# Two-layer pairwise field-interaction network with a three-layer MLP over gathered embeddings

A Trainium2 kernel in raw Bass, and a series of changes to it. Each change is traced through the code, then its result is given.

The kernel handles 1024 rows as 8 tiles of 128, and each tile as 4 chunks of 4 embedding columns; `run` unrolls the first and last steps and puts the middle ones in a loop of 6 iterations. GpSimd gathers 39 embedding fields into `emb`, VectorE splits them into three bf16 parts, and TensorE transposes the parts and spreads rows with 0/1 matrices into PSUM. VectorE forms the pairwise products in `zf` and `zj`, TensorE contracts them with `w1` and `w2` into `l1_acc` and `l2_acc`, ScalarE applies bias and Relu, and the sync queue replicates `x1` into `x1r` by DMA. VectorE sums over the embedding columns into `p1` and `p2`, and TensorE and ScalarE run the MLP of a finished tile during the first step of the next tile. Counting semaphores alone order the engines: after the setup waits, each threshold is a running count over chunks, tiles or layers, and `mlp_mm`, `mlp_act` and `y_free` start with credits.

## The inputs

The reference program's inputs, by name, type and shape:

~~~text
dense_ctx: float32 [1024, 16]
ids: int32 [1024, 39]
tbl_0: float32 [1000, 16]
tbl_1: float32 [12500, 16]
tbl_2: float32 [1250, 16]
tbl_3: float32 [12500, 16]
tbl_4: float32 [12500, 16]
tbl_5: float32 [125000, 16]
tbl_6: float32 [1250, 16]
tbl_7: float32 [1000, 16]
tbl_8: float32 [1000, 16]
tbl_9: float32 [1250, 16]
tbl_10: float32 [12500, 16]
tbl_11: float32 [1000, 16]
tbl_12: float32 [125000, 16]
tbl_13: float32 [1000, 16]
tbl_14: float32 [12500, 16]
tbl_15: float32 [1000, 16]
tbl_16: float32 [12500, 16]
tbl_17: float32 [12500, 16]
tbl_18: float32 [12500, 16]
tbl_19: float32 [1000, 16]
tbl_20: float32 [125000, 16]
tbl_21: float32 [1250, 16]
tbl_22: float32 [12500, 16]
tbl_23: float32 [12500, 16]
tbl_24: float32 [125000, 16]
tbl_25: float32 [1250, 16]
tbl_26: float32 [12500, 16]
tbl_27: float32 [12500, 16]
tbl_28: float32 [125000, 16]
tbl_29: float32 [125000, 16]
tbl_30: float32 [12500, 16]
tbl_31: float32 [1000, 16]
tbl_32: float32 [1250, 16]
tbl_33: float32 [1250, 16]
tbl_34: float32 [12500, 16]
tbl_35: float32 [12500, 16]
tbl_36: float32 [12500, 16]
tbl_37: float32 [1250, 16]
tbl_38: float32 [12500, 16]
W_top1: float32 [272, 512]
b_top1: float32 [512]
W_top2: float32 [512, 256]
b_top2: float32 [256]
W_top3: float32 [256, 1]
L0_rec_W1: float32 [128, 39, 39]
L0_rec_b1: float32 [128]
L0_rec_W2: float32 [128, 128, 39]
L0_rec_b2: float32 [128]
~~~

## The kernel

This version passes the check below.

~~~python
from contextlib import ExitStack
import numpy as np
import concourse.bass as bass
from concourse import mybir
F32 = mybir.dt.float32
F32R = mybir.dt.float32r
BF16 = mybir.dt.bfloat16
I32 = mybir.dt.int32
ALU = mybir.AluOpType
ACT = mybir.ActivationFunctionType
AX = mybir.AxisListType
P = 128
B, M, D = 1024, 39, 16
S = 128
NCTX, N1, N2 = 16, 512, 256
DC = 4
CH = DC * P
TILES = B // P
CPT = D // DC
CHUNKS = TILES * CPT
PARTS = 3
KP = 3
NF = 7
NK = M // 2 + 1
ML, HL = 4, 32
NG = S // HL
NJ = 10
NSPREAD = 1 + NF + NJ
F_ROWS = [M * min(KP, NK - KP * t) for t in range(NF)]
J_ROWS = [HL * min(ML, M - ML * j) for j in range(NJ)]
WHOLE, BY_DVE, BY_POOL = "whole", "dve", "pool"
F_MODE = [[WHOLE] * NF] * CPT
J_MODE = [[WHOLE] * NJ] * CPT
SEQ = [("T", 0), ("J", 0), ("A", 0), ("F", 0), ("J", 1), ("F", 1), ("J", 2), ("F", 2),
       ("J", 3), ("F", 3), ("J", 4), ("F", 4), ("J", 5), ("F", 5), ("J", 6), ("F", 6),
       ("X1", 0), ("J", 7), ("J", 8), ("J", 9), ("X2", 0)]
NS = len(SEQ)
MLP_AT = {7: 1, 11: 2, 15: 3}
SPREAD_AHEAD = 4
SUB_LAG = 2
X_LAG = 2
ACC_LAG = 3
GATHER_SHARE = {3: range(0, 11), 0: range(11, 22), 1: range(22, 33), 2: range(33, 39)}
PARTS_AT = 14
Z_RING, H_RING = 4, 2
def spread_matrices():
    sel = np.zeros((PARTS * M, NSPREAD, P), np.float32)
    for part in range(PARTS):
        for k in range(KP):
            for h in range(M):
                sel[part * M + h, 0, k * M + h] = 1.0
                for t in range(NF):
                    if KP * t + k < NK:
                        sel[part * M + (h + KP * t + k) % M, 1 + t, k * M + h] = 1.0
        for j in range(NJ):
            for m in range(ML):
                if ML * j + m < M:
                    sel[part * M + ML * j + m, 1 + NF + j, m * HL:(m + 1) * HL] = 1.0
    return sel
def pair_weights(w1):
    w1 = np.asarray(w1)
    ahead = np.zeros((P, NF, S), w1.dtype)
    back = np.zeros((P, NF, S), w1.dtype)
    for t in range(NF):
        for k in range(KP * t, min(KP * t + KP, NK)):
            for h in range(M):
                p = (k - KP * t) * M + h
                ahead[p, t] = w1[:, h, (h + k) % M]
                if k:
                    back[p, t] = w1[:, (h + k) % M, h]
    return ahead, back
def cross_weights(w2):
    w2 = np.asarray(w2)
    out = np.zeros((ML, HL, NJ, NG, S), w2.dtype)
    for j in range(NJ):
        for m in range(ML):
            if ML * j + m < M:
                out[m, :, j] = w2[:, :, ML * j + m].T.reshape(NG, HL, S).transpose(1, 0, 2)
    return out.reshape(P, NJ, NG, S)
def build(nc, dram, tables, out):
    f_split = any(m != WHOLE for row in F_MODE for m in row)
    j_split = any(m != WHOLE for row in J_MODE for m in row)
    with ExitStack() as ctx:
        def sb(name, shape, dt=F32):
            return ctx.enter_context(nc.sbuf_tensor(name, shape, dt))
        def ps(name, shape, dt=F32):
            return ctx.enter_context(nc.psum_tensor(name, shape, dt))
        def sem(name):
            return ctx.enter_context(nc.semaphore(name))
        w2 = sb("w2", [P, NJ, NG, S])
        w2h = sb("w2h", [P, NJ, NG, S], F32R) if j_split else None
        w2l = sb("w2l", [P, NJ, NG, S], F32R) if j_split else None
        w1 = sb("w1", [P, NF, S])
        w1h = sb("w1h", [P, NF, S], F32R) if f_split else None
        w1l = sb("w1l", [P, NF, S], F32R) if f_split else None
        spread = sb("spread", [P, NSPREAD, P], BF16)
        wt1 = sb("wt1", [P, 3, N1])
        wt2 = sb("wt2", [P, N1 // P, N2])
        wt3 = sb("wt3", [P, N2 // P])
        bias1 = sb("bias1", [P, 1])
        bias2 = sb("bias2", [P, 1])
        biast1 = sb("biast1", [P, N1 // P])
        biast2 = sb("biast2", [P, N2 // P])
        ident = sb("ident", [P, P], BF16)
        ctx_t = sb("ctx_t", [P, P])
        idx = sb("idx", [P, M], I32)
        emb = sb("emb", [P, M * D])
        rest = sb("rest", [P, M * D])
        embp = sb("embp", [P, PARTS, M * D], BF16)
        e_t = sb("e_t", [P, 2, CH], BF16)
        a_sb = sb("a_sb", [P, 2, CH])
        zf = sb("zf", [P, Z_RING, CH])
        zfh = sb("zfh", [P, H_RING, CH], F32R) if f_split else None
        zfl = sb("zfl", [P, H_RING, CH], F32R) if f_split else None
        zj = sb("zj", [P, Z_RING, NG, CH])
        zjh = sb("zjh", [P, H_RING, NG, CH], F32R) if j_split else None
        zjl = sb("zjl", [P, H_RING, NG, CH], F32R) if j_split else None
        x1 = sb("x1", [P, 2, CH])
        x1r = sb("x1r", [P, 2, NG, CH])
        x2 = sb("x2", [P, 2, CH])
        acc1 = sb("acc1", [P, CH])
        acc2 = sb("acc2", [P, CH])
        p1 = sb("p1", [P, P])
        p2 = sb("p2", [P, P])
        h1 = sb("h1", [P, N1 // P, P])
        h2 = sb("h2", [P, N2 // P, P])
        y = sb("y", [P, 1])
        w1_back = zj[:, 0, :, :].rearrange("p g n -> p (g n)")[:, 0:NF * S]
        spread_f = zj[:, 1:3, :, :].rearrange("p r g n -> p (r g n)")[0:PARTS * M, 0:NSPREAD * P]
        ident_f = x1[:, 0, 0:P]
        bank_f = ps("bank_f", [P, 2, CH])
        bank_j = ps("bank_j", [P, 2, CH])
        l1_acc = ps("l1_acc", [P, CH])
        l2_acc = ps("l2_acc", [P, 2, CH])
        misc = ps("misc", [P, CH])
        misc_t = misc[:, :].bitcast(BF16)
        in_w2, in_w1, in_small = sem("in_w2"), sem("in_w1"), sem("in_small")
        in_spread, in_ident = sem("in_spread"), sem("in_ident")
        in_idx, in_ctx, in_emb = sem("in_idx"), sem("in_ctx"), sem("in_emb")
        gather_begun, out_done = sem("gather_begun"), sem("out_done")
        spread_ready, w1_summed = sem("spread_ready"), sem("w1_summed")
        w_rounded, w_ready = sem("w_rounded"), sem("w_ready")
        parts_step, parts_done = sem("parts_step"), sem("parts_done")
        transposed, et_ready = sem("transposed"), sem("et_ready")
        f_spread, j_spread, a_copied = sem("f_spread"), sem("j_spread"), sem("a_copied")
        f_made, j_made = sem("f_made"), sem("j_made")
        f_rounded, j_rounded = sem("f_rounded"), sem("j_rounded")
        f_sub = {BY_DVE: sem("f_sub_dve"), BY_POOL: sem("f_sub_pool")}
        j_sub = {BY_DVE: sem("j_sub_dve"), BY_POOL: sem("j_sub_pool")}
        f_used, j_used = sem("f_used"), sem("j_used")
        x1_done, x2_done, x1_spread = sem("x1_done"), sem("x2_done"), sem("x1_spread")
        acc1_done, acc2_done = sem("acc1_done"), sem("acc2_done")
        p1_done, p2_done = sem("p1_done"), sem("p2_done")
        mlp_mm, mlp_act, y_free = sem("mlp_mm"), sem("mlp_act"), sem("y_free")
        def upto(i, q, per_chunk, t=0):
            return i * (CPT * per_chunk) + (q * per_chunk + t)
        def mlp_upto(tile, layer):
            return (tile + 1) * 3 + layer
        def split_upto(modes, kinds, i, q, t):
            n = len(modes[0])
            row = [m in kinds for r in modes for m in r]
            k = q * n + t
            while k < 0:
                i, k = i - 1, k + CPT * n
            while k > CPT * n:
                i, k = i + 1, k - CPT * n
            return i * sum(row) + sum(row[:k])
        def wait(eng, s, value):
            if isinstance(value, int) and value <= 0:
                return
            eng.wait_ge(s, value)
        class Work:
            def __init__(self, modes, made, rounded, sub, used, z, zh, zl):
                self.modes, self.n = modes, len(modes[0])
                self.made, self.rounded, self.sub, self.used = made, rounded, sub, used
                self.z, self.zh, self.zl = z, zh, zl
            def mode(self, q, t):
                k = (q * self.n + t) % (CPT * self.n)
                return self.modes[k // self.n][k % self.n]
            def slot(self, q, t, ring):
                return (q * self.n + t) % ring
            def z_free(self, eng, i, q, t):
                u = t - Z_RING
                mode = self.mode(q, u)
                if mode == WHOLE:
                    wait(eng, self.used, upto(i, q, self.n, u + 1))
                else:
                    wait(eng, self.rounded, split_upto(self.modes, (BY_DVE, BY_POOL), i, q, u + 1))
                    wait(eng, self.sub[mode], split_upto(self.modes, (mode,), i, q, u + 1))
            def part_free(self, eng, i, q, t):
                wait(eng, self.used, upto(i, q, self.n, t - H_RING + 1))
        F = Work(F_MODE, f_made, f_rounded, f_sub, f_used, zf, zfh, zfl)
        J = Work(J_MODE, j_made, j_rounded, j_sub, j_used, zj, zjh, zjl)
        def has(kind, c):
            if c is None:
                return True
            return 0 <= c < CHUNKS if kind in ("J", "X2") else 0 <= c + 1 < CHUNKS
        def item(i, q, c, k):
            dq = k // NS
            kind, t = SEQ[k % NS]
            if not has(kind, None if c is None else c + dq):
                return None
            q += dq
            return kind, t, i, q if kind in ("J", "X2") else q + 1
        LOOP_TILES = TILES - 2
        def run(eng, step):
            step(0, -1, -1)
            step(0, 0, 0)
            step(0, 1, 1)
            with eng.Fori(0, LOOP_TILES) as i:
                for q in range(2, CPT + 2):
                    step(i, q, None)
            for c in range(CPT * LOOP_TILES + 2, CHUNKS + 1):
                step(c // CPT, c % CPT, c)
        def norm(i, q):
            return i + q // CPT, q % CPT
        block = ctx.enter_context(nc.Block())
        @block.sync
        def _(sp):
            sp.sem_inc(mlp_mm, 3)
            sp.sem_inc(mlp_act, 3)
            sp.sem_inc(y_free, 1)
            sp.dma_start(idx[:, :], dram["ids"][0:P, :]).then_inc(in_idx, 16)
            sp.dma_start(spread_f, dram["spread"]).then_inc(in_spread, 16)
            sp.dma_start(ident_f, dram["ident"]).then_inc(in_ident, 16)
            sp.dma_start(w1[:, :, :], dram["w1_ahead"]).then_inc(in_w1, 16)
            sp.dma_start(w1_back, dram["w1_back"].rearrange("p t s -> p (t s)")).then_inc(in_w1, 16)
            sp.dma_start(w2[:, :, :, :], dram["w2"]).then_inc(in_w2, 16)
            sp.dma_start(wt1[:, 0:2, :], dram["W_top1"][0:2 * S, :].rearrange("(k p) n -> p k n", p=P)
                         ).then_inc(in_small, 16)
            sp.dma_start(wt1[0:NCTX, 2, :], dram["W_top1"][2 * S:, :]).then_inc(in_small, 16)
            sp.dma_start(wt2[:, :, :], dram["W_top2"].rearrange("(k p) n -> p k n", p=P)).then_inc(in_small, 16)
            for dst, name in ((wt3, "W_top3"), (bias1, "b1"), (bias2, "b2"), (biast1, "b_top1"),
                              (biast2, "b_top2")):
                sp.dma_start(dst[:, :], dram[name]).then_inc(in_small, 16)
            def step(i, q, c):
                tile, cq = norm(i, q)
                if cq == CPT - 1 and (c is None or tile + 2 < TILES):
                    rows = bass.ds((tile + 2) * P, P)
                    wait(sp, in_emb, (tile + 2) * (16 * M))
                    sp.dma_start(idx[:, :], dram["ids"][rows, :]).then_inc(in_idx, 16)
                if cq == 0 and (c is None or c > 0):
                    store(tile - 1)
                for k in range(NS):
                    it = item(i, q, c, k - X_LAG)
                    if it and it[0] == "X1":
                        spread_x1(it[2], it[3])
            def spread_x1(i, q):
                s = q % 2
                wait(sp, x1_done, upto(i, q, 1, 1))
                for r in range(ML):
                    for g in range(NG):
                        sp.dma_start(x1r[HL * r:HL * (r + 1), s, g, :], x1[HL * g:HL * (g + 1), s, :]
                                     ).then_inc(x1_spread, 16)
            def store(tile):
                row = tile * P
                sp.wait_ge(mlp_mm, mlp_upto(tile, 0))
                sp.dma_start(ctx_t[0:NCTX, :], dram["ctx_t"][:, bass.ds(row, P)]).then_inc(in_ctx, 16)
                sp.wait_ge(mlp_act, mlp_upto(tile, 3))
                sp.dma_start(out[bass.ds(row, P), :], y[:, :]).then_inc(out_done, 16)
                sp.wait_ge(out_done, (tile + 1) * 16)
                sp.sem_inc(y_free, 1)
            run(sp, step)
            sp.wait_ge(out_done, 16 * TILES)
        @block.gpsimd
        def _(pool):
            def gather(tile, fields):
                for f in fields:
                    if f == 0:
                        wait(pool, parts_done, tile)
                        pool.wait_ge(in_idx, (tile + 1) * 16)
                        pool.sem_inc(gather_begun, 1)
                    nc.gpsimd.indirect_dma_start(
                        out=emb[:, f * D:(f + 1) * D], out_offset=None, in_=tables[f],
                        in_offset=bass.IndirectOffsetOnAxis(ap=idx[:, f:f + 1], axis=0),
                    ).then_inc(in_emb, 16)
            def subtract(w, t, i, q):
                if w.mode(q, t) != BY_POOL:
                    return
                w.part_free(pool, i, q, t)
                pool.wait_ge(w.rounded, split_upto(w.modes, (BY_DVE, BY_POOL), i, q, t + 1))
                zs, hs = w.slot(q, t, Z_RING), w.slot(q, t, H_RING)
                nc.gpsimd.tensor_tensor(w.zl[:, hs], w.z[:, zs], w.zh[:, hs].bitcast(F32),
                                        ALU.subtract).then_inc(w.sub[BY_POOL], 1)
            def step(i, q, c):
                tile, cq = norm(i, q)
                tile += 2 if cq == CPT - 1 else 1
                fields = list(GATHER_SHARE[cq]) if c is None or tile < TILES else []
                for k in range(NS):
                    if fields and k % 2 == 0:
                        gather(tile, [fields.pop(0)])
                    it = item(i, q, c, k - SUB_LAG)
                    if it and it[0] in "FJ":
                        subtract(F if it[0] == "F" else J, it[1], it[2], it[3])
            gather(0, range(M))
            run(pool, step)
        @block.scalar
        def _(act):
            act.wait_ge(in_ident, 16)
            nc.scalar.copy(ident[:, :], ident_f).then_inc(spread_ready, 1)
            act.wait_ge(in_spread, 16)
            nc.scalar.copy(spread[0:PARTS * M, :, :].rearrange("p u n -> p (u n)"), spread_f
                           ).then_inc(spread_ready, 1)
            if f_split:
                act.wait_ge(w1_summed, 1)
                nc.scalar.copy(w1h[:, :, :], w1[:, :, :]).then_inc(w_rounded, 1)
            if j_split:
                act.wait_ge(in_w2, 16)
                nc.scalar.copy(w2h[:, :, :, :], w2[:, :, :, :]).then_inc(w_rounded, 1)
            act.wait_ge(in_small, 16 * 8)
            def copy_transposed(i, q):
                act.wait_ge(transposed, upto(i, q, 1, 1))
                wait(act, j_spread, upto(i, q - 1, NJ))
                nc.scalar.copy(e_t[0:PARTS * M, q % 2, :], misc_t[0:PARTS * M, 0:CH]).then_inc(et_ready, 1)
            def copy_a(i, q):
                act.wait_ge(f_spread, upto(i, q, 1 + NF, 1))
                wait(act, f_made, upto(i, q - 1, NF))
                nc.scalar.copy(a_sb[:, q % 2, :], bank_f[:, 0, :]).then_inc(a_copied, 1)
            def round_z(w, t, i, q):
                if w.mode(q, t) == WHOLE:
                    return
                w.part_free(act, i, q, t)
                act.wait_ge(w.made, upto(i, q, w.n, t + 1))
                nc.scalar.copy(w.zh[:, w.slot(q, t, H_RING)], w.z[:, w.slot(q, t, Z_RING)]
                               ).then_inc(w.rounded, 1)
            def end_layer1(i, q):
                act.wait_ge(f_used, upto(i, q, NF, NF))
                wait(act, x1_spread, upto(i, q - 1, 16 * ML * NG))
                wait(act, acc1_done, upto(i, q - 1, 1))
                wait(act, j_made, upto(i, q - 1, NJ))
                nc.scalar.activation(x1[:, q % 2, :], l1_acc[:, :], ACT.Relu, bias=bias1[:, 0:1]
                                     ).then_inc(x1_done, 1)
            def end_layer2(i, q):
                act.wait_ge(j_used, upto(i, q, NJ, NJ))
                wait(act, acc2_done, upto(i, q - 1, 1))
                nc.scalar.activation(x2[:, q % 2, :], l2_acc[:, q % 2, :], ACT.Relu, bias=bias2[:, 0:1]
                                     ).then_inc(x2_done, 1)
            def mlp(tile, layer):
                act.wait_ge(mlp_mm, mlp_upto(tile, layer))
                if layer == 3:
                    act.wait_ge(y_free, tile + 1)
                    nc.scalar.copy(y[:, :], misc[:, 0:1]).then_inc(mlp_act, 1)
                    return
                dst, bias, n = ((h1, biast1, N1), (h2, biast2, N2))[layer - 1]
                for k in range(n // P):
                    last = nc.scalar.activation(dst[:, k, :], misc[:, k * P:(k + 1) * P], ACT.Relu,
                                                bias=bias[:, k:k + 1])
                last.then_inc(mlp_act, 1)
            def step(i, q, c):
                tile, cq = norm(i, q)
                for k in range(NS):
                    it = item(i, q, c, k)
                    if it and it[0] == "T":
                        copy_transposed(it[2], it[3])
                    if it and it[0] == "A":
                        copy_a(it[2], it[3])
                    if it and it[0] in "FJ":
                        round_z(F if it[0] == "F" else J, it[1], it[2], it[3])
                    it = item(i, q, c, k - X_LAG)
                    if it and it[0] == "X1":
                        end_layer1(it[2], it[3])
                    if it and it[0] == "X2":
                        end_layer2(it[2], it[3])
                    if cq == 0 and (c is None or c > 0) and k in MLP_AT:
                        mlp(tile - 1, MLP_AT[k])
            run(act, step)
        @block.vector
        def _(dve):
            dve.wait_ge(in_w1, 32)
            nc.vector.tensor_tensor(w1[:, :, :].rearrange("p t s -> p (t s)"),
                                    w1[:, :, :].rearrange("p t s -> p (t s)"), w1_back,
                                    ALU.add).then_inc(w1_summed, 1)
            if f_split:
                dve.wait_ge(w1_summed, 1)
                dve.wait_ge(w_rounded, 1)
                nc.vector.tensor_tensor(w1l[:, :, :], w1[:, :, :], w1h[:, :, :].bitcast(F32),
                                        ALU.subtract).then_inc(w_ready, 1)
            if j_split:
                dve.wait_ge(w_rounded, 1 + f_split)
                nc.vector.tensor_tensor(w2l[:, :, :, :], w2[:, :, :, :], w2h[:, :, :, :].bitcast(F32),
                                        ALU.subtract).then_inc(w_ready, 1)
            dve.wait_ge(w1_summed, 1)
            dve.wait_ge(spread_ready, 2)
            def make_parts(tile):
                dve.wait_ge(in_emb, (tile + 1) * (16 * M))
                wait(dve, transposed, tile * CPT)
                nc.vector.tensor_copy(embp[:, 0, :], emb[:, :]).then_inc(parts_step, 1)
                dve.wait_ge(parts_step, tile * 3 + 1)
                nc.vector.tensor_tensor(rest[:, :], emb[:, :], embp[:, 0, :], ALU.subtract
                                        ).then_inc(parts_step, 1)
                dve.wait_ge(parts_step, tile * 3 + 2)
                nc.vector.tensor_copy(embp[:, 1, :], rest[:, :]).then_inc(parts_step, 1)
                dve.wait_ge(parts_step, tile * 3 + 3)
                nc.vector.tensor_tensor(embp[:, 2, :], rest[:, :], embp[:, 1, :], ALU.subtract
                                        ).then_inc(parts_done, 1)
            def make_f(t, i, q):
                dve.wait_ge(f_spread, upto(i, q, 1 + NF, t + 2))
                if t == 0:
                    dve.wait_ge(a_copied, upto(i, q, 1, 1))
                F.z_free(dve, i, q, t)
                nc.vector.tensor_tensor(zf[:, F.slot(q, t, Z_RING), :], a_sb[:, q % 2, :],
                                        bank_f[:, (t + 1) % 2, :], ALU.mult).then_inc(f_made, 1)
            def make_j(t, i, q):
                dve.wait_ge(j_spread, upto(i, q, NJ, t + 1))
                if t == 0:
                    dve.wait_ge(x1_spread, upto(i, q, 16 * ML * NG, 16 * ML * NG))
                J.z_free(dve, i, q, t)
                e_row = bank_j[:, t % 2:t % 2 + 1, :].broadcast_to([P, NG, CH])
                nc.vector.tensor_tensor(zj[:, J.slot(q, t, Z_RING)], x1r[:, q % 2], e_row,
                                        ALU.mult).then_inc(j_made, 1)
            def subtract(w, t, i, q):
                if w.mode(q, t) != BY_DVE:
                    return
                w.part_free(dve, i, q, t)
                dve.wait_ge(w.rounded, split_upto(w.modes, (BY_DVE, BY_POOL), i, q, t + 1))
                zs, hs = w.slot(q, t, Z_RING), w.slot(q, t, H_RING)
                nc.vector.tensor_tensor(w.zl[:, hs], w.z[:, zs], w.zh[:, hs].bitcast(F32),
                                        ALU.subtract).then_inc(w.sub[BY_DVE], 1)
            def sum_d(i, q, x, x_done, acc, acc_done, p, p_done):
                tile, cq = norm(i, q)
                dve.wait_ge(x_done, upto(i, q, 1, 1))
                if cq == 0:
                    wait(dve, p_done, tile)
                    nc.vector.tensor_copy(acc[:, :], x[:, q % 2, :]).then_inc(acc_done, 1)
                    return
                dve.wait_ge(acc_done, upto(i, q, 1))
                nc.vector.tensor_tensor(acc[:, :], acc[:, :], x[:, q % 2, :], ALU.add).then_inc(acc_done, 1)
                if cq == CPT - 1:
                    dve.wait_ge(acc_done, upto(i, q, 1, 1))
                    dve.wait_ge(mlp_mm, mlp_upto(tile, 0))
                    nc.vector.tensor_reduce(p[:, :], acc[:, :].rearrange("p (d b) -> p b d", d=DC),
                                            AX.X, ALU.add).then_inc(p_done, 1)
            def step(i, q, c):
                tile, cq = norm(i, q)
                if c == -1:
                    make_parts(0)
                for k in range(NS):
                    it = item(i, q, c, k)
                    if it and it[0] == "F":
                        make_f(it[1], it[2], it[3])
                    if it and it[0] == "J":
                        make_j(it[1], it[2], it[3])
                    it = item(i, q, c, k - SUB_LAG)
                    if it and it[0] in "FJ":
                        subtract(F if it[0] == "F" else J, it[1], it[2], it[3])
                    it = item(i, q, c, k - ACC_LAG)
                    if it and it[0] == "X1":
                        sum_d(it[2], it[3], x1, x1_done, acc1, acc1_done, p1, p1_done)
                    if it and it[0] == "X2":
                        sum_d(it[2], it[3], x2, x2_done, acc2, acc2_done, p2, p2_done)
                    if k == PARTS_AT and cq == 2 and (c is None or tile + 1 < TILES):
                        make_parts(tile + 1)
            run(dve, step)
        @block.tensor
        def _(pe):
            pe.wait_ge(spread_ready, 2)
            pe.wait_ge(w1_summed, 1)
            pe.wait_ge(in_w2, 16)
            wait(pe, w_ready, f_split + j_split)
            pe.wait_ge(in_small, 16 * 8)
            emb_by_d = embp[:, :, :].rearrange("p a (f d) -> p d (a f)", d=D)
            def transpose_chunk(i, q, c):
                tile, cq = norm(i, q)
                pe.wait_ge(parts_done, tile + 1)
                wait(pe, et_ready, upto(i, q, 1))
                if c is None or c > 0:
                    pe.wait_ge(mlp_act, mlp_upto(tile - (1 if cq < 2 else 0), 0))
                for d in range(DC):
                    last = nc.tensor.transpose(misc_t[0:PARTS * M, d * P:(d + 1) * P],
                                               emb_by_d[:, cq * DC + d, :], ident[:, :])
                last.then_inc(transposed, 1)
            def spread_f_rows(u, i, q):
                if u == 0:
                    pe.wait_ge(et_ready, upto(i, q, 1, 1))
                if u == 2:
                    pe.wait_ge(a_copied, upto(i, q, 1, 1))
                else:
                    wait(pe, f_made, upto(i, q, NF, u - 2 if u > 2 else u - 1))
                nc.tensor.matmul(bank_f[:, u % 2, :], spread[0:PARTS * M, u, :],
                                 e_t[0:PARTS * M, q % 2, :], start=True, stop=True).then_inc(f_spread, 1)
            def spread_j_rows(t, i, q):
                wait(pe, j_made, upto(i, q, NJ, t - 1))
                nc.tensor.matmul(bank_j[:, t % 2, :], spread[0:PARTS * M, 1 + NF + t, :],
                                 e_t[0:PARTS * M, q % 2, :], start=True, stop=True).then_inc(j_spread, 1)
            def contract(w, t, i, q, acc, rows, tiles):
                mode = w.mode(q, t)
                if mode == WHOLE:
                    pe.wait_ge(w.made, upto(i, q, w.n, t + 1))
                    passes = [(0, 3)]
                else:
                    pe.wait_ge(w.rounded, split_upto(w.modes, (BY_DVE, BY_POOL), i, q, t + 1))
                    passes = [(1, 4), (2, 4), (1, 5)]
                for k, (a, b) in enumerate(passes):
                    if b == 5:
                        pe.wait_ge(w.sub[mode], split_upto(w.modes, (mode,), i, q, t + 1))
                    for g, ops in enumerate(tiles):
                        last = nc.tensor.matmul(acc, ops[a][0:rows], ops[b][0:rows],
                                                start=(t == 0 and k == 0 and g == 0),
                                                stop=(t == w.n - 1 and k == len(passes) - 1
                                                      and g == len(tiles) - 1))
                last.then_inc(w.used, 1)
            def contract_f(t, i, q):
                if t == 0:
                    wait(pe, x1_done, upto(i, q, 1))
                zs, hs = F.slot(q, t, Z_RING), F.slot(q, t, H_RING)
                split = F.mode(q, t) != WHOLE
                contract(F, t, i, q, l1_acc[:, :], F_ROWS[t],
                         [(w1[:, t, :], split and w1h[:, t, :], split and w1l[:, t, :],
                           zf[:, zs, :], split and zfh[:, hs, :], split and zfl[:, hs, :])])
            def contract_j(t, i, q):
                if t == 0:
                    wait(pe, x2_done, upto(i, q - 1, 1))
                zs, hs = J.slot(q, t, Z_RING), J.slot(q, t, H_RING)
                split = J.mode(q, t) != WHOLE
                contract(J, t, i, q, l2_acc[:, q % 2, :], J_ROWS[t],
                         [(w2[:, t, g, :], split and w2h[:, t, g, :], split and w2l[:, t, g, :],
                           zj[:, zs, g, :], split and zjh[:, hs, g, :], split and zjl[:, hs, g, :])
                          for g in range(NG)])
            def mlp(tile, layer):
                if layer == 1:
                    pe.wait_ge(p1_done, tile + 1)
                    pe.wait_ge(p2_done, tile + 1)
                    pe.wait_ge(in_ctx, (tile + 1) * 16)
                    if isinstance(tile, int) and tile == TILES - 1:
                        pe.wait_ge(et_ready, CHUNKS)
                    else:
                        pe.wait_ge(et_ready, upto(tile + 1, 1, 1, 1))
                    src = [(p1[:, :], wt1[:, 0, :]), (p2[:, :], wt1[:, 1, :]),
                           (ctx_t[0:NCTX, :], wt1[0:NCTX, 2, :])]
                    n = N1
                elif layer == 2:
                    pe.wait_ge(mlp_act, mlp_upto(tile, 1))
                    src = [(h1[:, k, :], wt2[:, k, :]) for k in range(N1 // P)]
                    n = N2
                else:
                    pe.wait_ge(mlp_act, mlp_upto(tile, 2))
                    for k in range(N2 // P):
                        last = nc.tensor.matmul(misc[:, 0:1], h2[:, k, :], wt3[:, k:k + 1],
                                                start=(k == 0), stop=(k == N2 // P - 1))
                    last.then_inc(mlp_mm, 1)
                    return
                for o in range(n // P):
                    for k, (x, w) in enumerate(src):
                        last = nc.tensor.matmul(misc[:, o * P:(o + 1) * P], w[:, o * P:(o + 1) * P], x,
                                                start=(k == 0), stop=(k == len(src) - 1))
                last.then_inc(mlp_mm, 1)
            def spread_item(it, c):
                if it is None:
                    return
                if it[0] == "T":
                    transpose_chunk(it[2], it[3], c)
                if it[0] == "A":
                    spread_f_rows(0, it[2], it[3])
                if it[0] == "F":
                    spread_f_rows(it[1] + 1, it[2], it[3])
                if it[0] == "J":
                    spread_j_rows(it[1], it[2], it[3])
            def step(i, q, c):
                tile, cq = norm(i, q)
                if c == -1:
                    for k in range(SPREAD_AHEAD):
                        spread_item(item(i, q, c, k), c)
                for k in range(NS):
                    it = item(i, q, c, k)
                    spread_item(item(i, q, c, k + SPREAD_AHEAD), c)
                    if it and it[0] == "F":
                        contract_f(it[1], it[2], it[3])
                    if it and it[0] == "J":
                        contract_j(it[1], it[2], it[3])
                    if cq == 0 and (c is None or c > 0) and k in MLP_AT:
                        mlp(tile - 1, MLP_AT[k])
            run(pe, step)
def kernel(**inputs):
    from concourse import bacc
    from concourse.bass_utils import run_bass_kernel_spmd
    nc = bacc.Bacc("TRN2", target_bir_lowering=False, num_devices=1)
    arrays = {}
    def load(name, a):
        a = np.ascontiguousarray(a)
        arrays[name] = a
        return nc.dram_tensor(name, a.shape, mybir.dt.from_np(a.dtype), kind="ExternalInput").ap()
    def columns(a):
        return np.asarray(a).reshape(-1, P).T
    ahead, back = pair_weights(inputs["L0_rec_W1"])
    dram = {
        "ids": load("ids", inputs["ids"]),
        "spread": load("spread_const", spread_matrices().reshape(PARTS * M, NSPREAD * P)),
        "ident": load("ident_const", np.eye(P, dtype=np.float32)),
        "w1_ahead": load("w1_ahead", ahead),
        "w1_back": load("w1_back", back),
        "w2": load("w2_pairs", cross_weights(inputs["L0_rec_W2"])),
        "ctx_t": load("ctx_transposed", np.asarray(inputs["dense_ctx"]).T),
        "W_top1": load("w_top1", inputs["W_top1"]),
        "W_top2": load("w_top2", inputs["W_top2"]),
        "W_top3": load("w_top3", columns(inputs["W_top3"])),
        "b1": load("cin_b1", columns(inputs["L0_rec_b1"])),
        "b2": load("cin_b2", columns(inputs["L0_rec_b2"])),
        "b_top1": load("mlp_b1", columns(inputs["b_top1"])),
        "b_top2": load("mlp_b2", columns(inputs["b_top2"])),
    }
    tables = [load(f"tbl_{f}", inputs[f"tbl_{f}"]) for f in range(M)]
    out = nc.dram_tensor("y_out", (B, 1), F32, kind="ExternalOutput").ap()
    build(nc, dram, tables, out)
    result = run_bass_kernel_spmd(nc, [arrays], core_ids=[0])
    return result.results[0]["y_out"]
~~~

## The check

Each version is built for the chip and then run in the instruction-level simulator with its race detector on. The run must end, and the outputs must be finite and agree with the reference within bounds. A version can fail by a data race (a PSUM bank conflict among them), a semaphore race, a deadlock, NaN or inf, wrong values, a read of memory that it has not written, or a refusal by the build. The simulator fills memory that was never written with NaN and refuses most reads of bytes that still belong to an earlier tile.

## Change 1, to the kernel above

~~~diff
--- before.py
+++ after.py
@@ -217,9 +217,6 @@
         block = ctx.enter_context(nc.Block())
         @block.sync
         def _(sp):
-            sp.sem_inc(mlp_mm, 3)
-            sp.sem_inc(mlp_act, 3)
-            sp.sem_inc(y_free, 1)
             sp.dma_start(idx[:, :], dram["ids"][0:P, :]).then_inc(in_idx, 16)
             sp.dma_start(spread_f, dram["spread"]).then_inc(in_spread, 16)
             sp.dma_start(ident_f, dram["ident"]).then_inc(in_ident, 16)
~~~

The three `sem_inc` calls with which the sync engine credits `mlp_mm`, `mlp_act` and `y_free` at the start are removed, and every threshold stays as it was. Two things are to be checked: whether `mlp_mm` can reach `mlp_upto(0, 0)` before `sum_d` writes `p1` for the first tile, and whether `y_free` can reach 1 before the first copy into `y`.

`mlp_mm` is now raised only by the tensor engine's `mlp`, whose layer 1 waits for `p1_done` and `p2_done` at 1. `sum_d` raises those only after `mlp_mm` reaches `mlp_upto(0, 0)`, 3, while the count is 0: a circle. `y_free` is raised only in `store`, after tile 0's copy into `y`, and that copy waits for `y_free` at 1: another circle.

A third wait is met before both. Chunks 0, 1 and 2 are transposed in the steps with `c` of -1 and 0, where `if c is None or c > 0` skips the wait. Chunk 3 is transposed in the step with `c` of 1, and waits for `mlp_act` at `mlp_upto(0, 0)`, 3. `mlp_act` is 0. The scalar engine raises it only after `mlp_mm` reaches `mlp_upto(0, 1)`, 4, and the matmuls that raise `mlp_mm` stand behind this transpose in the tensor engine's program. `transposed` and `x1_done` stay at 3; `spread_x1` for chunk 3 needs `x1_done` at 4, and `make_j` for chunk 2 needs spreads that also stand behind this transpose, so the engines all stop.

Verdict: it deadlocks.

Result: the version deadlocked.

~~~text
DeadlockException: Deadlock detected!
simulate(): machine quiescent with 42 timeline(s) still parked — deadlock:
  core 0 I-129: parked on SemWait { wait: SyncWait { sync_type: semaphore, id: 131, ant_name: Some("x1_done"), wait_mode: sem_ge_reg, wait_value: None, wait_reg: Some("SP_tmp_126") }, receive_overhead_ns: 0 }
  core 0 I-2225: parked on DeviceAcquire { device: Engine { engine: PE, component: WAIT_STAGE }, role: OTHER, parts: DeviceParts { mask: 65535, mode: 0 } }
  core 0 I-2225: parked on SemWait { wait: SyncWait { sync_type: semaphore, id: 139, ant_name: Some("mlp_act"), wait_mode: sem_ge_imm, wait_value: Some(3), wait_reg: None }, receive_overhead_ns: 29 }
  core 0 I-2226: parked on DeviceAcquire { device: Engine { engine: PE, component: WAIT_STAGE }, role: OTHER, parts: DeviceParts { mask: 65535, mode: 0 } }
[cut]
~~~

## Change 2, to the kernel above

~~~diff
--- before.py
+++ after.py
@@ -427,7 +427,7 @@
                 nc.vector.tensor_tensor(acc[:, :], acc[:, :], x[:, q % 2, :], ALU.add).then_inc(acc_done, 1)
                 if cq == CPT - 1:
                     dve.wait_ge(acc_done, upto(i, q, 1, 1))
-                    dve.wait_ge(mlp_mm, mlp_upto(tile, 0))
+                    wait(dve, mlp_mm, tile * 3)
                     nc.vector.tensor_reduce(p[:, :], acc[:, :].rearrange("p (d b) -> p b d", d=DC),
                                             AX.X, ALU.add).then_inc(p_done, 1)
             def step(i, q, c):
~~~

In `sum_d`, the wait on `mlp_mm` before the `tensor_reduce` takes the threshold `tile * 3` in place of `mlp_upto(tile, 0)`, and the starting credits stay. Two things are to be checked: whether the write of `p1` is ordered after the previous tile's layer 1 matmuls that read `p1`, and whether the same holds for `p2`.

`mlp_mm` starts at 3, so layer 1 of tile t-1 brings it to 3t + 1. The new threshold, 3t, is lower and does not itself hold the `tensor_reduce` back until those matmuls have read `p1`. But `sum_d` writes `p1` on chunk 3 of tile t, after `x1_done` for that chunk. That `x1` needs the chunk's `f_used`, hence its spreads, hence its transpose. For `cq` 3, `transpose_chunk` waits for `mlp_act` at `mlp_upto(t, 0)`, 3t + 3: the credit plus all layers of the earlier tiles. The scalar engine's layer 1 for tile t-1 waited for `mlp_mm` at 3t + 1. That increment sits on the last matmul, and the Trainium skill (TensorE: Matmul & The Clock Gate) states that matmuls complete in program order. The reads of `p1` therefore precede the write.

`p2` is written after `x2_done` for the same chunk, which needs `j_used`, then `j_made`. `make_j` at `t == 0` waits for that chunk's `x1_spread`, which follows its `x1_done`, so the same chain orders `p2`. For tile 0 there is no earlier reader.

Verdict: it passes the check.

Result: the version passed the check.

## Change 3, to the kernel above

~~~diff
--- before.py
+++ after.py
@@ -256,10 +256,8 @@
                 row = tile * P
                 sp.wait_ge(mlp_mm, mlp_upto(tile, 0))
                 sp.dma_start(ctx_t[0:NCTX, :], dram["ctx_t"][:, bass.ds(row, P)]).then_inc(in_ctx, 16)
-                sp.wait_ge(mlp_act, mlp_upto(tile, 3))
+                sp.wait_ge(mlp_act, tile * 3 + 3)
                 sp.dma_start(out[bass.ds(row, P), :], y[:, :]).then_inc(out_done, 16)
-                sp.wait_ge(out_done, (tile + 1) * 16)
-                sp.sem_inc(y_free, 1)
             run(sp, step)
             sp.wait_ge(out_done, 16 * TILES)
         @block.gpsimd
~~~

`store` waits for `mlp_act` at `tile * 3 + 3` instead of `mlp_upto(tile, 3)`, and it no longer waits on `out_done` or increments `y_free`; the starting credits stay. Two things are to be checked: whether that `mlp_act` threshold is reached only after the tile's copy into `y`, and whether `y_free` reaches `tile + 1` for every tile.

`mlp_act` starts at 3 from `sp.sem_inc(mlp_act, 3)` and gains one per layer, so tile t's copy into `y` brings it to 3 + 3t + 3. The new threshold for tile 0 is 3, which the credit alone meets. `store` for tile 0 runs in the iteration with `i` of 0, at `q` of 4. Its wait on `mlp_mm` at `mlp_upto(0, 0)`, 3, is also met by credit; it issues the load of `ctx_t` and directly after it the store of `y`.

The first copy into `y` is tile 0's layer 3. That needs layers 1 and 2, and the layer 1 matmuls wait for `in_ctx` at 16, raised by the `ctx_t` load issued just before the store. No other line writes `y`, so the store reads it while it has never been written.

`y_free` has its credit of 1 and no other increment left. Tile 1's copy waits for 2 and would never run. That is a second fault, but it lies one iteration later than the store of tile 0, so the unwritten read comes first.

Verdict: it reads memory that it has not written, or goes out of bounds.

Result: the version read memory that it had not written, or went out of bounds.

~~~text
RuntimeError: Attempt to read data for sbuf tensor y (id: 35) accessed memory that's uninitialized
~~~
